# A change to a kernel

A Trainium2 kernel in raw Bass. Each change is traced through the code before it is run; then its result is given, and at the end why.

## The inputs

From the reference program:

~~~python
kernel_name = 'mk_seq_postln_d1_jaxref_r8_4a6538'
_drawn_inputs = setup_inputs
def setup_inputs(seed: int=0):
    np.random.seed(seed)
    _w = jnp.asarray
    def _L0_attn_setup():
        import jax, jax.numpy as jnp
        import numpy as np
        D_MODEL = 128
        NUM_HEADS = 16
        HEAD_DIM = D_MODEL // NUM_HEADS
        MAX_SEQ_LEN = 256
        def _rope_tables(seq_len, head_dim):
            inv_freq = 1.0 / 10000.0 ** (jnp.arange(0, head_dim, 2, dtype=jnp.float32) / head_dim)
            pos = jnp.arange(seq_len, dtype=jnp.float32)
            freqs = jnp.einsum('i,j->ij', pos, inv_freq)
            return (jnp.cos(freqs), jnp.sin(freqs))
        def _apply_rope(x, cos_half, sin_half):
            x_even = x[..., ::2]
            x_odd = x[..., 1::2]
            rot_even = x_even * cos_half - x_odd * sin_half
            rot_odd = x_even * sin_half + x_odd * cos_half
            return jnp.stack([rot_even, rot_odd], axis=-1).reshape(x.shape)
        key = jax.random.key(seed)
        ks = jax.random.split(key, 9)
        B, S = (2, 256)
        glorot = lambda k: jax.random.normal(k, (D_MODEL, D_MODEL), dtype=jnp.float32) * (1.0 / np.sqrt(D_MODEL))
        return {'x': jax.random.normal(ks[0], (B, S, D_MODEL), dtype=jnp.float32), 'wq': glorot(ks[1]), 'bq': jnp.zeros((D_MODEL,), jnp.float32), 'wk': glorot(ks[2]), 'bk': jnp.zeros((D_MODEL,), jnp.float32), 'wv': glorot(ks[3]), 'bv': jnp.zeros((D_MODEL,), jnp.float32), 'wo': glorot(ks[4]), 'bo': jnp.zeros((D_MODEL,), jnp.float32)}
    _L0_attn_in = _L0_attn_setup()
    def _L0_ffn_setup():
        import jax, jax.numpy as jnp
        import numpy as np
        H = 128
        E = 8
        B, S = (4, 256)
        key = jax.random.key(seed)
        k1, k2, k3, k4 = jax.random.split(key, 4)
        x = jax.random.normal(k1, (B, S, H), dtype=jnp.float32)
        wg = jax.random.normal(k2, (H, E), dtype=jnp.float32) * 0.02
        W = jax.random.normal(k3, (E, H, H), dtype=jnp.float32) * 0.02
        b = jax.random.normal(k4, (E, H), dtype=jnp.float32) * 0.02
        return {'x': x, 'wg': wg, 'W': W, 'b': b}
    _L0_ffn_in = _L0_ffn_setup()
    _d = {'L0_attn_x': _L0_attn_in['x'], 'L0_attn_wq': _L0_attn_in['wq'], 'L0_attn_bq': _L0_attn_in['bq'], 'L0_attn_wk': _L0_attn_in['wk'], 'L0_attn_bk': _L0_attn_in['bk'], 'L0_attn_wv': _L0_attn_in['wv'], 'L0_attn_bv': _L0_attn_in['bv'], 'L0_attn_wo': _L0_attn_in['wo'], 'L0_attn_bo': _L0_attn_in['bo'], 'L0_ffn_wg': _L0_ffn_in['wg'], 'L0_ffn_W': _L0_ffn_in['W'], 'L0_ffn_b': _L0_ffn_in['b']}
    _x0 = _d['L0_attn_x']
    _d['L0_attn_x'] = jax.random.normal(jax.random.fold_in(jax.random.key(seed), 1), (16, 256, 128), dtype=_x0.dtype)
    del _x0
    return _d
def setup_inputs(seed=0):
    import zlib
    import numpy as np
    out = dict(_drawn_inputs(seed))
    spreads = {'L0_attn_bq': (0.0, 0.456),
     'L0_attn_bk': (0.0, 0.573),
     'L0_attn_bv': (0.0, 0.1),
     'L0_attn_bo': (0.0, 0.1)}
    factors = {'L0_ffn_b': 8.0}
    for name, (base, spread) in spreads.items():
        noise = np.random.default_rng([zlib.crc32(name.encode()), seed]).standard_normal(out[name].shape)
        drawn = base * np.exp(spread * noise) if base else spread * noise
        out[name] = jnp.asarray(drawn.astype(out[name].dtype))
    for name, factor in factors.items():
        out[name] = (out[name] * factor).astype(out[name].dtype)
    return out
~~~

## The kernel

This version passes the check below. Parts that the changes do not touch are left out, as marked.

~~~python
import numpy as np
import concourse.bass as bass
from concourse import mybir
from contextlib import ExitStack
B, S, D = 16, 256, 128
H, HD = 16, 8
E = 8
TOK_TILES = S // 128
CAPACITY = B * S // E
PAIRS, PH = 8, 2
BLK = 64
NBLK = S // BLK
TERMS = 6
Q_PARTS, K_PARTS = ((0, 1, 2), (3, 4), (5,)), ((0, 3, 5), (1, 4), (2,))
SCORE_ROWS = PH * HD * TERMS
MAX_ROWS = 3 * (H // 2)
EPS = 1e-5
NEG = -3.0e9
BIG = float(2.0 ** 100)
SCALE = float(1.0 / np.sqrt(np.float32(HD)))
V_PITCH = 128 + PH * HD
V_ROW = PAIRS * V_PITCH
CHUNKS = [((j,), (2 * h, 2 * h + 1)) for j in range(2) for h in range(4)]
CHUNKS += [((2,), (0, 1, 2, 3)), ((2,), (4, 5, 6, 7)), ((3,), tuple(range(PAIRS)))]
NCH = len(CHUNKS)
B_SLOT, PV_SLOT, SLOTS = 2, 3, NCH + 3
EARLY = 2
CONSTS = {}
def _layout():
    at = 0
    for name, w in (("ident", 128), ("before", 128), ("cos", S), ("sin", S), ("mask_a", BLK), ("mask_b", BLK),
                    ("stacked", BLK), ("head_cols", PH * HD), ("head_is", PH), ("tie", E), ("max_sel", H // 2)):
        CONSTS[name] = (at, w)
        at += w
    return at
NCONST = _layout()
def width(j):
    return S - BLK * j
def group_columns(chunk):
    return sum(width(j) for j in chunk[0])
def columns_of(chunk):
    return group_columns(chunk) * len(chunk[1])
def parts_of(chunk):
    blocks, groups = chunk
    return [(j, g, group_columns(chunk) * i + sum(width(b) for b in blocks[:n]))
            for i, g in enumerate(groups) for n, j in enumerate(blocks)]
def layer_kernel(nc, x, wq, bq, wk, bk, wv, bv, wo, bo, wg, W, b, const, expert_rows, out):
    f32, fr, bf = mybir.dt.float32, mybir.dt.float32r, mybir.dt.bfloat16
    ALU, ACT, AX = mybir.AluOpType, mybir.ActivationFunctionType, mybir.AxisListType
# ... lines 50 to 52 left out
    plain = nc.dram_tensor("plain_parts", shape, bf, kind="Internal").ap()
    with ExitStack() as ctx:
        def sb(name, shape, dt=f32):
            return ctx.enter_context(nc.sbuf_tensor(name, shape, dt))
        def pb(name, shape):
            return ctx.enter_context(nc.psum_tensor(name, shape, f32))
        def sem(name):
            return ctx.enter_context(nc.semaphore(name))
        cst = sb("cst", [128, NCONST])
        def C(name, rows=slice(0, 128)):
            at, w = CONSTS[name]
            return cst[rows, at:at + w]
# ... lines 65 to 72 left out
        PR = 3
# ... lines 74 to 83 left out
        ident_bf = sb("ident_bf", [128, 128], bf)
        mask_a_bf, mask_b_bf = sb("mask_a_bf", [128, BLK], bf), sb("mask_b_bf", [128, BLK], bf)
        stacked_bf = sb("stacked_bf", [128, BLK], bf)
        before_bf, ones_bf = sb("before_bf", [128, 128], bf), sb("ones_bf", [128, 128], bf)
        zero = sb("zero", [128, 1])
# ... lines 89 to 95 left out
        v_rows = sb("v_rows", [128, 2, 128])
        q_diag = [sb(f"q_diag{p}", [128, PAIRS, NBLK, PH, BLK], bf) for p in range(2)]
        k_plain = [sb(f"k_plain{p}", [128, PAIRS, S], bf) for p in range(2)]
        row_max = sb("row_max", [128, NBLK, PAIRS])
        max_wide, max_rest = sb("max_wide", [128, NBLK, H]), sb("max_rest", [128, NBLK, H])
        max_parts = sb("max_parts", [128, NBLK, 64], bf)
        max_rows = sb("max_rows", [2 * MAX_ROWS, S], bf)
        v_diag = [sb(f"v_diag{p}", [128, NBLK, V_ROW]) for p in range(2)]
        k_diag = [sb(f"k_diag{p}", [128, PAIRS, NBLK, PH, BLK], bf) for p in range(2)]
        q_plain = [sb(f"q_plain{p}", [128, PAIRS, S], bf) for p in range(2)]
        weighted, sums = sb("weighted", [128, S]), sb("sums", [128, S])
        inv_den = sb("inv_den", [128, S])
        attn = sb("attn", [128, S])
        x_res, x_bias = sb("x_res", [128, 2, 128]), sb("x_bias", [128, 2, 128])
        z1, x1, z2 = sb("z1", [128, 2, 128]), sb("x1", [128, 2, 128]), sb("z2", [128, 2, 128])
        y_sel, y_out = sb("y_sel", [128, 2, 128]), sb("y_out", [128, 2, 128])
        st1, mv1, rs1 = sb("st1", [128, 2, 6]), sb("mv1", [128, 2, 2]), sb("rs1", [128, 2])
        st2, mv2, rs2 = sb("st2", [128, 2, 6]), sb("mv2", [128, 2, 2]), sb("rs2", [128, 2])
        x1t_hi, x1t_lo = sb("x1t_hi", [128, S], fr), sb("x1t_lo", [128, S], fr)
        logits = sb("logits", [128, 2, E])
        top, below, e_gate = sb("top", [128, 2]), sb("below", [128, 2, E]), sb("e_gate", [128, 2, E])
        e_sum, gate = sb("e_sum", [128, 2]), sb("gate", [128, 2])
        rank, first = sb("rank", [128, 2, E]), sb("first", [128, 2])
        chosen, chosen_f = sb("chosen", [128, 2, E], bf), sb("chosen_f", [128, 2, E])
        seen = sb("seen", [128, E], bf)
        kept, n_kept, gate_kept = sb("kept", [128, 2, E]), sb("n_kept", [128, 2]), sb("gate_kept", [128, 2])
        route = sb("route", [128, S], fr)
        ps_a = [pb(f"ps_a{i}", [128, 512]) for i in range(2)]
        ps_b = [pb(f"ps_b{i}", [128, 512]) for i in range(2)]
        ps_pv = pb("ps_pv", [128, 2, S])
        ps_m = pb("ps_m", [128, 2, 512])
        ps_n = pb("ps_n", [128, 512])
        ps_log = ps_n[:, 0:4 * E].rearrange("p (t w e) -> p t w e", t=2, w=2)
        ps_loc = ps_n[:, 32:32 + 2 * E].rearrange("p (t e) -> p t e", t=2)
        ps_route = ps_n[0:E, 64:64 + S]
        names = []
        names += """w_loaded late_loaded tables_loaded x_loaded res_loaded parts_written
                    aops_loaded0 aops_loaded1 bops_loaded0 bops_loaded1 maxrows_loaded stored""".split()
        names += """start_dve start_pool start_act swapped w_split bias_ps bias_done late_dve late_pe""".split()
        names += """xt_ready xh_done xl_done qk_ready roped rot_done""".split()
        names += """rot1_done rest_done rot2_done rot3_done""".split()
        names += """a_ready a_taken widened parted ex_ready maxrows_done v_ready vrows_done v_done""".split()
        names += """b_ready exp_done pv_ready""".split()
        names += """pv_copied sums_copied den_done normed xb_done y_ready z1_done st1_done mv1_done ve1_done
                    rs1_done x1_done""".split()
        names += """x1t_ready x1h_done x1l_done logits_ready logits_done top_done below_done egate_done gate_sum
                    gate_done rank_done first_done chosen_done seen_done loc_ready route_done nkept_done gk_done
                    moe_ready moe_taken""".split()
        names += """z2_done st2_done mv2_done ve2_done rs2_done out_done""".split()
        s_ = {name: sem(name) for name in names}
        def after(eng, name, t, per=1, k=0):
            n = t * per + k
            if isinstance(n, int):
                n = min(n, B * per)
                if n <= 0:
                    return
            eng.wait_ge(s_[name], n)
        def parts_free(eng, a):
            after(eng, "parts_written", a, PARTS_WRITTEN)
        def of_seq(v, t):
            return v[t] if isinstance(t, int) else v[bass.ds(t, 1)].squeeze(0)
        def diag_block(t, g, j):
            return t[:, g, j, :, :].rearrange("p h r -> p (h r)")
        def diag_rows(t, hl):
            n = HD * TERMS
            return t[n * hl:n * hl + n, :, :, hl, :].rearrange("p g j r -> p (g j) r")
        def head_rows(parts, hl):
            return parts[hl].rearrange("d t g (j r) -> (d t) (g j) r", r=BLK)
        def max_part(i):
            return max_parts[:, :, 0:2 * MAX_ROWS].rearrange("p j (half t m) -> p j half t m", half=2, t=3)[:, :, :, i, :]
        def by_half(t):
            return t[:, :, :].rearrange("p j (half m) -> p j half m", half=2)
        def is_step(s, which):
            return isinstance(s, int) and s == which
        def has(t):
            return not isinstance(t, int) or 0 <= t < B
        def maxima_at(slot, a, b):
            if slot < NCH - EARLY:
                return (b, slot + EARLY) if has(b) else (None, 0)
            if slot >= SLOTS - EARLY:
                return (a, slot - (SLOTS - EARLY)) if has(a) else (None, 0)
            return None, 0
        block = ctx.enter_context(nc.Block())
        def all_steps(eng, step):
            for s in range(-2, 3):
                step(s, s % 2, lambda o: (s + o) // 2)
            with eng.Fori(0, (B - 6) // 2) as u:
                for k in range(2):
                    step(u * 2 + (3 + k), (3 + k) % 2, lambda o: u + (3 + k + o) // 2)
            for s in range(B - 3, B + 2):
                step(s, s % 2, lambda o: (s + o) // 2)
        W_LOADED, LATE_LOADED = 7 * 16, 5 * 16
        PARTS_WRITTEN, OPS_LOADED = 2 * TERMS * 16, (1 + PH) * 16
        @block.sync
        def _(sp):
# ... lines 191 to 203 left out
            def step(s, p, half):
# ... lines 205 to 212 left out
                if has(a):
                    def write(src, part, done):
                        after(sp, done, a, 1, 1)
                        sp.nop(nofuse=True)
                        for qk, taus in ((0, Q_PARTS[part]), (1, K_PARTS[part])):
                            for tau in taus:
                                sp.dma_start(of_seq(plain, a)[qk, :, :, tau].rearrange("h d g x -> (h d) (g x)"),
                                             src[:, qk, :]).then_inc(s_["parts_written"], 16)
# ... lines 221 to 245 left out
        def _(pool):
            def inverse_deviation(mv, rs, n, d):
                after(pool, f"mv{n}_done", d, 2, 2)
                pool.nop(nofuse=True)
                pool.tensor_scalar(rs[:, :], mv[:, :, 1], EPS, None, ALU.add).then_inc(s_[f"ve{n}_done"], 1)
                after(pool, f"ve{n}_done", d, 1, 1)
                pool.tensor_tensor(rs[:, :], rs[:, :], minus_half[:, :], ALU.pow).then_inc(s_[f"rs{n}_done"], 1)
            def output(e):
                inverse_deviation(mv2, rs2, 2, e)
                after(pool, "rs2_done", e, 1, 1)
                after(pool, "stored", e, 16)
                pool.nop(nofuse=True)
                for t in range(2):
                    last = pool.tensor_scalar(y_out[:, t, :], z2[:, t, :], mv2[:, t, 0:1], rs2[:, t:t + 1],
                                              ALU.subtract, ALU.mult)
                last.then_inc(s_["out_done"], 1)
                after(pool, "out_done", e, 1, 1)
                pool.nop(nofuse=True)
                pool.dma_start(of_seq(out_t, e), y_out[:, :, :]).then_inc(s_["stored"], 16)
            def words(v):
                return v.bitcast(f32)
# ... lines 267 to 273 left out
            def start_late():
                pool.memset(words(q_diag[1][:, :, :, :, :].rearrange("p g j h r -> p (g j h r)")), 0.0)
                pool.memset(words(k_plain[1][:, :, :].rearrange("p g x -> p (g x)")), 0.0).then_inc(s_["start_pool"], 1)
                pool.memset(seen[:, :], 0.0)
                pool.memset(words(k_diag[1][:, :, :, :, :].rearrange("p g j h r -> p (g j h r)")), 0.0)
                pool.memset(words(q_plain[1][:, :, :].rearrange("p g x -> p (g x)")), 0.0).then_inc(s_["start_pool"], 1)
            def step(s, p, half):
# ... lines 281 to 292 left out
                if has(b):
# ... lines 294 to 297 left out
                    after(pool, "rot3_done", b + 1, 1, 1)
                    pool.nop(nofuse=True)
                    for jj in range(2):
                        for hl in range(PH):
                            dst = v_diag[p][BLK * hl:BLK * hl + BLK, jj:NBLK:2, :].rearrange("p t (g c) -> p t g c", c=V_PITCH)
                            src = v_rows[BLK * jj:BLK * jj + BLK, :, :].rearrange("p t (g c) -> p t g c", g=PAIRS)
                            last = pool.tensor_copy(dst[:, :, :, HD * hl:HD * hl + HD], src[:, :, :, HD * hl:HD * hl + HD])
                    last.then_inc(s_["v_done"], 1)
# ... lines 306 to 311 left out
                if has(n):
# ... lines 313 to 316 left out
                    after(pool, "rest_done", n, 1, 1)
                    pool.nop(nofuse=True)
                    pool.tensor_copy(rot_2[:, :, :], rot_rest[:, :, :]).then_inc(s_["rot2_done"], 1)
                    after(pool, "rot2_done", n, 1, 1)
# ... lines 321 to 328 left out
        def _(act):
            def mark_heads(p):
                act.wait_ge(s_["tables_loaded"], 16)
                act.wait_ge(s_["start_pool"], 2 + 2 * p)
                rows = slice(SCORE_ROWS, SCORE_ROWS + MAX_ROWS)
                for g in range(PAIRS):
                    at = PH * (g % 4)
                    last = act.activation(k_diag[p][rows, g, :, :, :],
                                          C("max_sel", rows)[:, at:at + PH].unsqueeze(1).unsqueeze(3)
                                          .broadcast_to([MAX_ROWS, NBLK, PH, BLK]), ACT.Copy)
                last.then_inc(s_["start_act"], 1)
            def copy_pairs(to, at):
                act.activation(to[0:64, :], ps_pv[64 * at:64 * at + 64, 0, :], ACT.Copy)
                return act.activation(to[64:128, :], ps_pv[64 - 64 * at:128 - 64 * at, 1, :], ACT.Copy)
            act.wait_ge(s_["start_dve"], 1)
            act.activation(v_diag[1][:, :, :], zero[:, :].unsqueeze(2).broadcast_to([128, NBLK, V_ROW]), ACT.Copy)\
                .then_inc(s_["start_act"], 1)
            def step(s, p, half):
                n, a, b, c, d = s + 2, s + 1, s, s - 1, s - 2
                for slot in range(SLOTS):
                    k = slot - B_SLOT
                    if has(c) and 0 <= k < NCH:
                        cols = columns_of(CHUNKS[k])
                        after(act, "b_ready", c, NCH, k + 1)
                        after(act, "pv_ready", c, NCH, k + 1 - PR)
                        act.activation(probs[:, k % PR, 0:cols], ps_b[k % 2][:, 0:cols], ACT.Exp, scale=SCALE)\
                            .then_inc(s_["exp_done"], 1)
                    if slot == 0 and has(d):
                        copy_pairs(weighted, 0).then_inc(s_["pv_copied"], 1)
                    if slot == 7 and has(d):
                        after(act, "x1t_ready", d, 1, 1)
                        act.activation(x1t_hi[:, :], ps_n[:, 0:S], ACT.Copy).then_inc(s_["x1h_done"], 1)
                    if slot == 7 and has(n):
                        after(act, "xt_ready", n, 1, 1)
                        after(act, "v_ready", n - 2, 1, 1)
                        act.activation(xt_hi[p][:, :], ps_m[:, 1, 0:S], ACT.Copy).then_inc(s_["xh_done"], 1)
                    if slot == 8 and has(b):
                        after(act, "v_ready", b, 1, 1)
                        after(act, "v_done", b)
                        act.activation(v_rows[:, :, :], ps_m[:, 0, 0:256].rearrange("p (t c) -> p t c", t=2), ACT.Copy)\
                            .then_inc(s_["vrows_done"], 1)
                    if slot == 6 and (is_step(s, -1) or is_step(s, 0)):
                        mark_heads(a)
                    if slot == 11 and has(b):
                        after(act, "ex_ready", b, 1, 1)
                        after(act, "maxrows_loaded", b, 2 * 16)
                        for jj in range(2):
                            last = act.activation(max_rows[:, :].rearrange("m (i jj r) -> m jj i r", i=2, jj=2)[:, jj],
                                                  ps_n[64 * jj:64 * jj + 2 * MAX_ROWS, 0:2 * BLK]
                                                  .rearrange("m (i r) -> m i r", i=2), ACT.Copy)
                        last.then_inc(s_["maxrows_done"], 1)
                        after(act, "maxrows_done", b, 1, 1)
                        after(act, "pv_ready", b - 2, NCH, NCH)
                        for half_at in range(2):
                            act.dma_start(q_plain[p][SCORE_ROWS:SCORE_ROWS + MAX_ROWS, 4 * half_at:4 * half_at + 4, :],
                                          max_rows[MAX_ROWS * half_at:MAX_ROWS * half_at + MAX_ROWS, :].unsqueeze(1)
                                          .broadcast_to([MAX_ROWS, 4, S])).then_inc(s_["maxrows_loaded"], 16)
                    if slot == 13 and has(c):
                        after(act, "pv_ready", c, NCH, NCH)
                        after(act, "normed", c)
                        copy_pairs(sums, 1).then_inc(s_["sums_copied"], 1)
                    if slot == 11 and has(n):
                        after(act, "rot_done", n, 1, 1)
                        parts_free(act, n)
                        act.activation(rot_1[:, :, :], rot[:, :, :], ACT.Copy).then_inc(s_["rot1_done"], 1)
                    if slot == 10 and has(d):
                        after(act, "below_done", d, 1, 1)
                        act.activation(e_gate[:, :, :], below[:, :, :], ACT.Exp).then_inc(s_["egate_done"], 1)
            all_steps(act, step)
        @block.vector
        def _(dve):
            dve.memset(zero[:, :], 0.0).then_inc(s_["start_dve"], 1)
            dve.memset(one[:, :], 1.0)
            dve.memset(v_diag[0][:, :, :], 0.0).then_inc(s_["start_dve"], 1)
            dve.wait_ge(s_["w_loaded"], W_LOADED)
            for i in (0, 2):
                for t, rows in ((w_in, 128), (bias_rows, 1)):
                    src, dst = (t[0:rows, i + o, :].rearrange("p (m two) -> p m two", two=2) for o in (0, 1))
                    dve.tensor_scalar(dst[:, :, 0], src[:, :, 1], -1.0, None, ALU.mult)
                    last = dve.tensor_copy(dst[:, :, 1], src[:, :, 0])
            last.then_inc(s_["swapped"], 1)
            def as_drawn(v):
                return v.rearrange("p (g h d) -> p g h d", g=PAIRS, h=PH)
            def group_last(v):
                return v.rearrange("p (h d g) -> p g h d", g=PAIRS, h=PH)
# ... lines 414 to 426 left out
            dve.wait_ge(s_["bias_ps"], 1)
            dve.tensor_copy(bias_cols[:, :], ps_n[:, 0:5]).then_inc(s_["bias_done"], 1)
            dve.wait_ge(s_["bias_done"], 1)
            def start_late():
                dve.tensor_copy(bv_wide[:, :], bias_cols[:, 4:5].broadcast_to([128, 128])).then_inc(s_["late_dve"], 1)
                dve.wait_ge(s_["late_pe"], 1)
                turned_w = ps_m[:, :, :].rearrange("p a (e f) -> p (a e) f", e=4)
                dve.tensor_copy(we_hi[:, :, :], turned_w).then_inc(s_["late_dve"], 1)
                dve.wait_ge(s_["late_dve"], 2)
                dve.tensor_tensor(we_lo[:, :, :], turned_w, we_hi[:, :, :].bitcast(f32), ALU.subtract)\
                    .then_inc(s_["late_dve"], 1)
                dve.wait_ge(s_["late_pe"], 2)
                dve.tensor_copy(out_bias[:, :], ps_n[:, 0:128]).then_inc(s_["late_dve"], 1)
                dve.tensor_copy(ident_bf[:, :], C("ident"))
                dve.tensor_copy(mask_a_bf[:, :], C("mask_a"))
                dve.tensor_copy(mask_b_bf[:, :], C("mask_b"))
                dve.tensor_copy(stacked_bf[:, :], C("stacked"))
                dve.tensor_copy(before_bf[:, :], C("before"))
                dve.memset(ones_bf[:, :], 1.0)
                dve.memset(route[:, :].bitcast(f32), 1.0)
                dve.wait_ge(s_["late_loaded"], LATE_LOADED)
                dve.tensor_copy(wg_parts[:, 0, :], wg_in[:, :])
                dve.wait_ge(s_["start_pool"], 2)
                dve.tensor_copy(route_rows[0:E, :], rows_in[:, :])
                dve.tensor_copy(route_rows[32:33, :], b_row[:, :]).then_inc(s_["late_dve"], 1)
                dve.wait_ge(s_["late_dve"], 5)
                dve.tensor_tensor(route_rows[64:65, :], b_row[:, :], route_rows[32:33, :].bitcast(f32), ALU.subtract)
                dve.tensor_tensor(wg_parts[:, 1, :], wg_in[:, :], wg_parts[:, 0, :].bitcast(f32), ALU.subtract)\
                    .then_inc(s_["late_dve"], 1)
                dve.wait_ge(s_["start_dve"], 2)
                dve.wait_ge(s_["start_act"], 1)
                for p in range(2):
                    wide = v_diag[p][:, :, :].rearrange("p t (g c) -> p t g c", c=V_PITCH)
                    ones_of = C("head_cols").unsqueeze(1).unsqueeze(1).broadcast_to([128, NBLK, 4, PH * HD])
                    dve.tensor_copy(wide[:, :, 0:4, 64:80], ones_of)
                    last = dve.tensor_copy(wide[:, :, 3:7, 80:96], ones_of)
                last.then_inc(s_["late_dve"], 1)
            def norm_stats(z, st, mv, n, d):
                after(dve, f"z{n}_done", d, 1, 1)
                for t in range(2):
                    dve.bn_stats(st[:, t, :], z[:, t, :]).then_inc(s_[f"st{n}_done"], 1)
                for t in range(2):
                    after(dve, f"st{n}_done", d, 2, t + 1)
                    dve.nop(nofuse=True)
                    dve.bn_aggr(mv[:, t, :], st[:, t, :]).then_inc(s_[f"mv{n}_done"], 1)
            def add_experts(e):
                after(dve, "out_done", e)
                for t in range(2):
                    after(dve, "moe_taken", e, 2, t + 1)
                    after(dve, "gk_done", e, 1, 1)
                    last = dve.scalar_tensor_tensor(out=z2[:, t, :], in0=y_sel[:, t, :], scalar=gate_kept[:, t:t + 1],
                                                    in1=x1[:, t, :], op0=ALU.mult, op1=ALU.add)
                last.then_inc(s_["z2_done"], 1)
            def select(d, t):
                after(dve, "moe_ready", d, 2, t + 1)
                dve.tensor_reduce(y_sel[:, t, :], ps_m[:, :, :].rearrange("p a (e f) -> p f (a e)", e=4),
                                  AX.X, ALU.max).then_inc(s_["moe_taken"], 1)
            def step(s, p, half):
                n, a, b, c, d, e = s + 2, s + 1, s, s - 1, s - 2, s - 3
                for slot in range(SLOTS):
                    t, k = maxima_at(slot, a, b)
                    if t is not None:
                        after(dve, "a_ready", t, NCH, k + 1)
                        if k == 0:
                            after(dve, "widened", t)
                        blocks, groups = CHUNKS[k]
                        scores = ps_a[k % 2][:, 0:columns_of(CHUNKS[k])].rearrange("p (g x) -> p g x", g=len(groups))
                        col = 0
                        for j in blocks:
                            last = dve.tensor_reduce(row_max[:, NBLK - 1 - j, groups[0]:groups[-1] + 1],
                                                     scores[:, :, col:col + width(j)], AX.X, ALU.max)
                            col += width(j)
                        last.then_inc(s_["a_taken"], 1)
                    if slot in (12, 13) and has(d):
                        select(d, slot - 12)
                    if slot in (1, 2) and has(d):
                        after(dve, "sums_copied", d, 1, 1)
                        half_cols = slice(128 * (slot - 1), 128 * slot)
                        dve.reciprocal(inv_den[:, half_cols], sums[:, half_cols]).then_inc(s_["den_done"], 1)
                    if slot == 2 and has(d):
                        after(dve, "pv_copied", d, 1, 1)
                        after(dve, "y_ready", d)
                        after(dve, "den_done", d, 2, 2)
                        dve.tensor_tensor(attn[:, :], weighted[:, :], inv_den[:, :], ALU.mult).then_inc(s_["normed"], 1)
                    if slot == 3 and has(e):
                        add_experts(e)
                    if slot == 4 and has(d):
                        after(dve, "y_ready", d, 1, 1)
                        after(dve, "xb_done", d, 1, 1)
                        dve.tensor_tensor(z1[:, :, :], ps_n[:, 0:2 * 128].rearrange("p (t f) -> p t f", t=2),
                                          x_bias[:, :, :], ALU.add).then_inc(s_["z1_done"], 1)
                        norm_stats(z1, st1, mv1, 1, d)
                    if slot == 5 and has(d):
                        after(dve, "rs1_done", d, 1, 1)
                        for t in range(2):
                            dve.tensor_scalar(x1[:, t, :], z1[:, t, :], mv1[:, t, 0:1], rs1[:, t:t + 1],
                                              ALU.subtract, ALU.mult).then_inc(s_["x1_done"], 1)
                    if slot == 11 and has(e):
                        norm_stats(z2, st2, mv2, 2, e)
                    if slot == 7 and has(d):
                        after(dve, "x1h_done", d, 1, 1)
                        dve.tensor_tensor(x1t_lo[:, :], ps_n[:, 0:S], x1t_hi[:, :].bitcast(f32), ALU.subtract)\
                            .then_inc(s_["x1l_done"], 1)
                    if slot == 8 and has(n):
# ... lines 531 to 533 left out
                    if slot == 9 and has(b):
                        after(dve, "a_taken", b, NCH, NCH)
                        dve.tensor_tensor(max_wide[:, :, :].rearrange("p i (g h) -> p (i g) h", g=PAIRS),
                                          row_max[:, :, :].rearrange("p i g -> p (i g)").unsqueeze(2)
                                          .broadcast_to([128, NBLK * PAIRS, PH]),
                                          C("head_is").unsqueeze(1).broadcast_to([128, NBLK * PAIRS, PH]), ALU.mult)\
                            .then_inc(s_["widened"], 1)
                        after(dve, "widened", b, 1, 1)
                        dve.tensor_copy(max_part(0), by_half(max_wide)).then_inc(s_["parted"], 1)
                        after(dve, "parted", b, 4, 1)
                        dve.tensor_tensor(by_half(max_rest), by_half(max_wide), max_part(0), ALU.subtract)\
                            .then_inc(s_["parted"], 1)
                        after(dve, "parted", b, 4, 2)
                        dve.tensor_copy(max_part(1), by_half(max_rest)).then_inc(s_["parted"], 1)
                        after(dve, "parted", b, 4, 3)
                        dve.tensor_tensor(max_part(2), by_half(max_rest), max_part(1), ALU.subtract)\
                            .then_inc(s_["parted"], 1)
                    if slot == 9 and has(d):
                        after(dve, "logits_ready", d, 1, 1)
# ... lines 553 to 571 left out
                    if slot == 10 and has(d):
                        after(dve, "egate_done", d, 1, 1)
                        dve.tensor_reduce(e_sum[:, :], e_gate[:, :, :], AX.X, ALU.add).then_inc(s_["gate_sum"], 1)
                        after(dve, "gate_sum", d, 1, 1)
                        dve.reciprocal(gate[:, :], e_sum[:, :]).then_inc(s_["gate_done"], 1)
                        after(dve, "loc_ready", d, 1, 1)
                        dve.tensor_scalar(route[0:E, :], ps_route, -1.0, BIG, ALU.add, ALU.mult)
                        dve.scalar_tensor_tensor(out=kept[:, :, :], in0=ps_loc, scalar=float(CAPACITY),
                                                 in1=chosen_f[:, :, :], op0=ALU.is_lt, op1=ALU.mult)\
                            .then_inc(s_["route_done"], 1)
                        after(dve, "route_done", d, 1, 1)
                        dve.tensor_reduce(n_kept[:, :], kept[:, :, :], AX.X, ALU.add).then_inc(s_["nkept_done"], 1)
                        after(dve, "nkept_done", d, 1, 1)
                        dve.tensor_tensor(gate_kept[:, :], n_kept[:, :], gate[:, :], ALU.mult).then_inc(s_["gk_done"], 1)
                    if slot == 10 and has(n):
                        after(dve, "qk_ready", n, 1, 1)
                        for i in range(2):
                            dve.scalar_tensor_tensor(out=rot_c[:, i, :], in0=ps_m[:, 0, S * i:S * i + S],
                                                     scalar=bias_cols[:, 2 * i:2 * i + 1], in1=C("cos"),
                                                     op0=ALU.add, op1=ALU.mult)
                            last = dve.scalar_tensor_tensor(out=rot_s[:, i, :], in0=ps_m[:, 1, S * i:S * i + S],
                                                            scalar=bias_cols[:, 2 * i + 1:2 * i + 2], in1=C("sin"),
                                                            op0=ALU.add, op1=ALU.mult)
                        last.then_inc(s_["roped"], 1)
                        after(dve, "roped", n, 1, 1)
                        after(dve, "rot3_done", n)
                        dve.tensor_tensor(rot[:, :, :], rot_c[:, :, :], rot_s[:, :, :], ALU.add).then_inc(s_["rot_done"], 1)
                    if slot == 10 and is_step(s, -2):
                        start_late()
            all_steps(dve, step)
            add_experts(B - 1)
            norm_stats(z2, st2, mv2, 2, B - 1)
        @block.tensor
        def _(pe):
            pe.wait_ge(s_["swapped"], 2)
            for i in range(5):
                row = bias_turned[0:1, i, :] if i < 4 else bias_rows[0:1, 4, :]
                mm = pe.matmul(ps_n[:, i:i + 1], row, one[0:1, 0:1], start=(i == 0), stop=True,
                               skip_group_check=True)
            mm.then_inc(s_["bias_ps"], 1)
            pe.wait_ge(s_["bias_done"], 1)
            pe.wait_ge(s_["tables_loaded"], 16)
            def start_late():
                pe.wait_ge(s_["late_loaded"], LATE_LOADED)
                pe.wait_ge(s_["roped"], 1)
                for e in range(E):
                    mm = pe.transpose(ps_m[:, e // 4, 128 * (e % 4):128 * (e % 4) + 128], w_exp[:, e, :], C("ident"))
                mm.then_inc(s_["late_pe"], 1)
                pe.wait_ge(s_["late_dve"], 1)
                pe.matmul(ps_n[:, 0:128], bv_wide[:, :], wo_in[:, :], start=True, stop=False)
                pe.matmul(ps_n[:, 0:128], one[0:1, :], bias_rows[0:1, 5, :], start=False, stop=True).then_inc(s_["late_pe"], 1)
                pe.wait_ge(s_["late_dve"], 4)
            def three(out, st, mv, start, stop):
                (sh, sl), (mh, ml) = st, mv
                pe.matmul(out, sh, mh, start=start, stop=False, skip_group_check=True)
                pe.matmul(out, sh, ml, start=False, stop=False, skip_group_check=True)
                return pe.matmul(out, sl, mh, start=False, stop=stop, skip_group_check=True)
            def experts(d, n, t):
                if t == 0:
                    if has(n):
                        after(pe, "roped", n, 1, 1)
                    else:
                        after(pe, "vrows_done", d + 2, 1, 1)
                else:
                    after(pe, "moe_taken", d, 2, 1)
                for h in range(2):
                    o = ps_m[:, h, :].rearrange("p (e f) -> p e f", e=4)
                    tok = slice(128 * t, 128 * t + 128)
                    three(o, (x1t_hi[:, tok], x1t_lo[:, tok]), (we_hi[:, 4 * h:4 * h + 4, :], we_lo[:, 4 * h:4 * h + 4, :]),
                          True, False)
                    if h == 0:
                        after(pe, "route_done", d, 1, 1)
                    mm = pe.matmul(ps_m[:, h, :], route[:, tok], route_rows[:, 512 * h:512 * h + 512],
                                   start=False, stop=True, skip_group_check=True)
                mm.then_inc(s_["moe_ready"], 1)
            def masks(dst, chunk, rows, at_end):
                blocks, groups = chunk
                at = width(blocks[0]) - BLK if at_end else 0
                v = dst[:, 0:columns_of(chunk)].rearrange("p (g x) -> p g x", g=len(groups))[:, :, at:at + BLK]
                rows = rows[:, :].unsqueeze(1).broadcast_to([128, len(groups), BLK])
                return pe.matmul(v, ident_bf[:, :], rows, start=False, stop=True, skip_group_check=True)
            def step(s, p, half):
                n, a, b, c, d = s + 2, s + 1, s, s - 1, s - 2
                q = 1 - p
                for slot in range(SLOTS):
                    k = slot - B_SLOT
                    if has(c) and 0 <= k < NCH:
                        if k == 0:
                            after(pe, f"bops_loaded{q}", half(-1), OPS_LOADED, OPS_LOADED)
                            if is_step(s, 1):
                                pe.wait_ge(s_["start_act"], 3)
                            after(pe, "maxrows_loaded", c, 2 * 16, 2 * 16)
                        after(pe, "exp_done", c, NCH, k - 1)
                        for i, (j, g, col) in enumerate(parts_of(CHUNKS[k])):
                            pe.matmul(ps_b[k % 2][:, col:col + width(j)], diag_block(k_diag[q], g, j),
                                      q_plain[q][:, g, BLK * j:S], start=(i == 0), stop=False, skip_group_check=True)
                        masks(ps_b[k % 2], CHUNKS[k], mask_b_bf, False).then_inc(s_["b_ready"], 1)
                    t, k = maxima_at(slot, a, b)
                    if t is not None:
                        at = p if t is b else q
                        if k == 0:
                            after(pe, f"aops_loaded{at}", half(0 if t is b else 1), OPS_LOADED, OPS_LOADED)
                        after(pe, "a_taken", t, NCH, max(k - 1, 0))
                        for i, (j, g, col) in enumerate(parts_of(CHUNKS[k])):
                            pe.matmul(ps_a[k % 2][:, col:col + width(j)], diag_block(q_diag[at], g, NBLK - 1 - j),
                                      k_plain[at][:, g, 0:width(j)], start=(i == 0), stop=False, skip_group_check=True)
                        masks(ps_a[k % 2], CHUNKS[k], mask_a_bf, True).then_inc(s_["a_ready"], 1)
                    if slot == 13 and has(d):
                        experts(d, n, 1)
                    if slot == 11 and has(b):
                        after(pe, "parted", b, 4, 4)
                        if has(d):
                            after(pe, "route_done", d, 1, 1)
                        for i in range(NBLK // 2):
                            mm = pe.matmul(ps_n[:, BLK * i:BLK * i + BLK],
                                           max_parts[:, 2 * i:2 * i + 2, :].rearrange("p i m -> p (i m)"), stacked_bf[:, :],
                                           start=(i == 0), stop=True, skip_group_check=True)
                        mm.then_inc(s_["ex_ready"], 1)
                    if slot == 12 and has(d):
                        experts(d, n, 0)
                    k = slot - PV_SLOT
                    if has(c) and 0 <= k < NCH:
                        after(pe, "exp_done", c, NCH, k + 1)
                        if k == 0:
                            after(pe, "v_done", c, 1, 1)
                            after(pe, "pv_copied", c)
                        for j, g, col in parts_of(CHUNKS[k]):
                            mm = pe.matmul(ps_pv[:, g // 4, BLK * j:S], v_diag[q][:, j, 128 * g:128 * g + 128],
                                           probs[:, k % PR, col:col + width(j)], start=(j == 0 and g == 0),
                                           stop=(k == NCH - 1), skip_group_check=True)
                        mm.then_inc(s_["pv_ready"], 1)
                    if slot == 4 and has(d):
                        after(pe, "normed", d, 1, 1)
                        after(pe, "maxrows_done", b)
                        for t in range(2):
                            mm = pe.matmul(ps_n[:, 128 * t:128 * t + 128], attn[:, 128 * t:128 * t + 128], wo_in[:, :],
                                           start=(t == 0), stop=True, skip_group_check=True)
                        mm.then_inc(s_["y_ready"], 1)
                    if slot == 7 and has(d):
                        after(pe, "x1_done", d, 2, 2)
                        for t in range(2):
                            mm = pe.transpose(ps_n[:, 128 * t:128 * t + 128], x1[:, t, :], C("ident"))
                        mm.then_inc(s_["x1t_ready"], 1)
                    if slot == 6 and has(b):
                        after(pe, "moe_taken", d - 1, 2, 2)
                        for t in range(2):
                            tok = slice(128 * t, 128 * t + 128)
                            mm = three(ps_m[:, 0, tok], (xt_hi[p][:, tok], xt_lo[p][:, tok]),
                                       (w_hi[:, 4, :], w_lo[:, 4, :]), t == 0, t == 1)
                        mm.then_inc(s_["v_ready"], 1)
                    if slot == 6 and has(n):
                        after(pe, "x_loaded", n, 16, 16)
                        after(pe, "moe_taken", d - 1, 2, 2)
                        for t in range(2):
                            mm = pe.transpose(ps_m[:, 1, 128 * t:128 * t + 128], x_in[:, t, :], C("ident"))
                        mm.then_inc(s_["xt_ready"], 1)
                    if slot == 9 and has(n):
                        after(pe, "xl_done", n, 1, 1)
# ... lines 730 to 733 left out
                        for i in range(2):
                            for o in range(2):
                                mm = three(ps_m[:, o, S * i:S * i + S], (w_hi[:, 2 * i + o, :], w_lo[:, 2 * i + o, :]),
                                           (xt_hi[p][:, :], xt_lo[p][:, :]), i == 0, i == 1)
                        mm.then_inc(s_["qk_ready"], 1)
                    if slot == 10 and is_step(s, -2):
                        start_late()
                    if slot == 11 and is_step(s, -1):
                        pe.wait_ge(s_["late_dve"], 7)
                    if slot == 8 and has(d):
                        after(pe, "x1l_done", d, 1, 1)
                        for t in range(2):
                            for i, xa in enumerate((x1t_hi, x1t_lo)):
                                mm = pe.matmul(ps_log[:, t], xa[:, 128 * t:128 * t + 128], wg_parts[:, :, :],
                                               start=(t == 0 and i == 0), stop=(i == 1), skip_group_check=True)
                        mm.then_inc(s_["logits_ready"], 1)
                    if slot == 10 and has(d):
                        after(pe, "chosen_done", d, 1, 1)
                        after(pe, "seen_done", d, 2)
                        pe.matmul(ps_loc, before_bf[:, :], chosen[:, :, :], start=True, stop=False, skip_group_check=True)
                        pe.matmul(ps_loc, ones_bf[:, :], seen[:, :].unsqueeze(1).broadcast_to([128, 2, E]),
                                  start=False, stop=False, skip_group_check=True)
                        pe.matmul(ps_loc[:, 1, :], ones_bf[:, :], chosen[:, 0, :], start=False, stop=True,
                                  skip_group_check=True)
                        for t in range(2):
                            mm = pe.transpose(ps_route[:, 128 * t:128 * t + 128], chosen_f[:, t, :], C("ident"))
                        mm.then_inc(s_["loc_ready"], 1)
            all_steps(pe, step)
def constants():
    c = np.zeros((128, NCONST), np.float32)
    def put(name, v, rows=slice(0, 128)):
        at, w = CONSTS[name]
        c[rows, at:at + w] = v
# ... lines 767 to 773 left out
    put("sin", np.sin(freqs[rows].astype(np.float64)))
    r, col = p % BLK, np.arange(BLK)
    put("mask_a", np.where(col[None, :] > r[:, None], NEG, 0.0))
    put("mask_b", np.where(col[None, :] < r[:, None], NEG, 0.0))
    put("stacked", r[:, None] == col[None, :])
    put("head_cols", (p[:, None] // BLK) == (np.arange(PH * HD)[None, :] // HD))
    put("head_is", (p[:, None] // BLK) == np.arange(PH)[None, :])
    put("tie", (E - np.arange(E))[None, :])
    put("max_sel", -((np.arange(MAX_ROWS)[:, None] % (H // 2)) == np.arange(H // 2)[None, :]).astype(np.float32),
        slice(SCORE_ROWS, SCORE_ROWS + MAX_ROWS))
    sel = np.repeat(np.eye(E, dtype=np.float32), 128, axis=1)
    return c, sel
_INS = ['L0_attn_x', 'L0_attn_wq', 'L0_attn_bq', 'L0_attn_wk', 'L0_attn_bk', 'L0_attn_wv', 'L0_attn_bv', 'L0_attn_wo',
        'L0_attn_bo', 'L0_ffn_wg', 'L0_ffn_W', 'L0_ffn_b']
def kernel(**inputs):
# ... lines 789 to 799 left out
    for name, a in arrays.items():
        args.append(nc.dram_tensor(name, a.shape, _mybir.dt.from_np(a.dtype), kind="ExternalInput").ap())
    args.append(nc.dram_tensor("out_0_dram", (B, S, D), _mybir.dt.float32, kind="ExternalOutput").ap())
# ... lines 803 to 806 left out
~~~

## The check

Each version is built for the chip and then run in the instruction-level simulator with its race detector on. The run must end, and the outputs must be finite and agree with the reference within bounds. A version can fail by a data race, a semaphore race, a deadlock, NaN or inf, wrong values, a read of memory that it has not written, or a refusal by the build. The simulator fills memory that was never written with NaN and refuses most reads of bytes that still belong to an earlier tile. The race detector takes semaphore waits and drains, with what follows from them, as order. Queue order serves between TensorE's matmuls and transposes, except in the row-tile case below; on another engine it does not order a compute instruction's write after an earlier compute instruction's read, whatever the distance. It also counts as data races, when nothing orders them, two engines on one PSUM bank and 32-partition quadrant, reads included; two matmuls from different row tiles of one tiling mode into one bank and quadrant; and two Pool instructions in which different Q7 cores both read or both write the same 16 partitions, the cores being counted from each operand's start partition. A wait on an engine's compute instruction covers its earlier compute instructions. Most reads of SBUF or PSUM bytes last written under another tensor's name are refused, padding included.

## Change 1, to the kernel above

~~~diff
--- before.py
+++ after.py
@@ -127,6 +127,7 @@
         ps_n = pb("ps_n", [128, 512])
         ps_log = ps_n[:, 0:4 * E].rearrange("p (t w e) -> p t w e", t=2, w=2)
         ps_loc = ps_n[:, 32:32 + 2 * E].rearrange("p (t e) -> p t e", t=2)
+        ps_max = ps_n[:, 64 + S:64 + S + 2 * BLK]
         ps_route = ps_n[0:E, 64:64 + S]
         names = []
         names += """w_loaded late_loaded tables_loaded x_loaded res_loaded parts_written
@@ -353,8 +354,6 @@
                         after(act, "pv_ready", c, NCH, k + 1 - PR)
                         act.activation(probs[:, k % PR, 0:cols], ps_b[k % 2][:, 0:cols], ACT.Exp, scale=SCALE)\
                             .then_inc(s_["exp_done"], 1)
-                    if slot == 0 and has(d):
-                        copy_pairs(weighted, 0).then_inc(s_["pv_copied"], 1)
                     if slot == 7 and has(d):
                         after(act, "x1t_ready", d, 1, 1)
                         act.activation(x1t_hi[:, :], ps_n[:, 0:S], ACT.Copy).then_inc(s_["x1h_done"], 1)
@@ -374,7 +373,7 @@
                         after(act, "maxrows_loaded", b, 2 * 16)
                         for jj in range(2):
                             last = act.activation(max_rows[:, :].rearrange("m (i jj r) -> m jj i r", i=2, jj=2)[:, jj],
-                                                  ps_n[64 * jj:64 * jj + 2 * MAX_ROWS, 0:2 * BLK]
+                                                  ps_max[64 * jj:64 * jj + 2 * MAX_ROWS, :]
                                                   .rearrange("m (i r) -> m i r", i=2), ACT.Copy)
                         last.then_inc(s_["maxrows_done"], 1)
                         after(act, "maxrows_done", b, 1, 1)
@@ -387,6 +386,7 @@
                         after(act, "pv_ready", c, NCH, NCH)
                         after(act, "normed", c)
                         copy_pairs(sums, 1).then_inc(s_["sums_copied"], 1)
+                        copy_pairs(weighted, 0).then_inc(s_["pv_copied"], 1)
                     if slot == 11 and has(n):
                         after(act, "rot_done", n, 1, 1)
                         parts_free(act, n)
@@ -497,16 +497,18 @@
                                                      scores[:, :, col:col + width(j)], AX.X, ALU.max)
                             col += width(j)
                         last.then_inc(s_["a_taken"], 1)
-                    if slot in (12, 13) and has(d):
-                        select(d, slot - 12)
-                    if slot in (1, 2) and has(d):
-                        after(dve, "sums_copied", d, 1, 1)
-                        half_cols = slice(128 * (slot - 1), 128 * slot)
-                        dve.reciprocal(inv_den[:, half_cols], sums[:, half_cols]).then_inc(s_["den_done"], 1)
-                    if slot == 2 and has(d):
-                        after(dve, "pv_copied", d, 1, 1)
-                        after(dve, "y_ready", d)
-                        after(dve, "den_done", d, 2, 2)
+                    if slot == 12 and has(d):
+                        select(d, 0)
+                    if slot == 1 and has(e):
+                        select(e, 1)
+                    if slot == 13 and has(c):
+                        after(dve, "sums_copied", c, 1, 1)
+                        for half_at in range(2):
+                            half_cols = slice(128 * half_at, 128 * half_at + 128)
+                            dve.reciprocal(inv_den[:, half_cols], sums[:, half_cols]).then_inc(s_["den_done"], 1)
+                        after(dve, "pv_copied", c, 1, 1)
+                        after(dve, "y_ready", c)
+                        after(dve, "den_done", c, 2, 2)
                         dve.tensor_tensor(attn[:, :], weighted[:, :], inv_den[:, :], ALU.mult).then_inc(s_["normed"], 1)
                     if slot == 3 and has(e):
                         add_experts(e)
@@ -599,6 +601,7 @@
                     if slot == 10 and is_step(s, -2):
                         start_late()
             all_steps(dve, step)
+            select(B - 1, 1)
             add_experts(B - 1)
             norm_stats(z2, st2, mv2, 2, B - 1)
         @block.tensor
@@ -676,14 +679,10 @@
                             pe.matmul(ps_a[k % 2][:, col:col + width(j)], diag_block(q_diag[at], g, NBLK - 1 - j),
                                       k_plain[at][:, g, 0:width(j)], start=(i == 0), stop=False, skip_group_check=True)
                         masks(ps_a[k % 2], CHUNKS[k], mask_a_bf, True).then_inc(s_["a_ready"], 1)
-                    if slot == 13 and has(d):
-                        experts(d, n, 1)
                     if slot == 11 and has(b):
                         after(pe, "parted", b, 4, 4)
-                        if has(d):
-                            after(pe, "route_done", d, 1, 1)
                         for i in range(NBLK // 2):
-                            mm = pe.matmul(ps_n[:, BLK * i:BLK * i + BLK],
+                            mm = pe.matmul(ps_max[:, BLK * i:BLK * i + BLK],
                                            max_parts[:, 2 * i:2 * i + 2, :].rearrange("p i m -> p (i m)"), stacked_bf[:, :],
                                            start=(i == 0), stop=True, skip_group_check=True)
                         mm.then_inc(s_["ex_ready"], 1)
@@ -700,6 +699,8 @@
                                            probs[:, k % PR, col:col + width(j)], start=(j == 0 and g == 0),
                                            stop=(k == NCH - 1), skip_group_check=True)
                         mm.then_inc(s_["pv_ready"], 1)
+                    if slot == 13 and has(d):
+                        experts(d, n, 1)
                     if slot == 4 and has(d):
                         after(pe, "normed", d, 1, 1)
                         after(pe, "maxrows_done", b)
~~~

### Trace

1. The hunks, in order.
- H1: new view `ps_max = ps_n[:, 320:448]` (64 + 256 = 320, width 2·64 = 128), in the single bank of `ps_n`.
- H2: ScalarE's slot-0 `copy_pairs(weighted, 0)` for d is removed (`ps_pv`, `weighted`, `pv_copied`).
- H3: ScalarE's slot-11 copy into `max_rows` reads `ps_max` instead of `ps_n[..., 0:128]`.
- H4: `copy_pairs(weighted, 0)` is added at slot 13 for c, behind the `sums` copy.
- H5: VectorE: `select(d, 0)` at slot 12, `select(e, 1)` at slot 1; reciprocals and the `attn` product move to slot 13 for c (`sums_copied`, `pv_copied`, `y_ready`, `den_done`, `normed`).
- H6: `select(B - 1, 1)` is added after the loop.
- H7: TensorE: `experts(d, n, 1)` leaves its early place in slot 13; `after(pe, "route_done", d, 1, 1)` is removed from slot 11; the slot-11 matmuls write `ps_max`.
- H8: `experts(d, n, 1)` is placed after the slot-13 PV matmuls.

Parts of the step functions are left out (lines 531 to 533, 553 to 571, 730 to 733 among them); nothing below rests on their content.

2. The layout of `ps_n` (H1). `ps_n` is `[128, 512]` fp32, 2048 bytes per partition, one bank. Columns: `ps_log` 0:32, `ps_loc` 32:48, `ps_route` 64:320 on partitions 0:8, `ps_max` 320:448. The ranges are disjoint and 448 ≤ 512. No space grows. The output `ps_max[:, 64i:64i+64]` has M = 2·64 = 128, so it covers all four quadrants. Both i = 0 and i = 1 are written before `ex_ready`, and ScalarE reads only after `after(act, "ex_ready", b, 1, 1)`, so the 128 columns read are written. `start=(i == 0)` clears the bank's bits, so i = 1 overwrites at 384:448; the values are right.

3. The removed wait (H7). The question: can the slot-11 matmuls into `ps_max` run while VectorE reads the same bank?
- VectorE slot 10, for d: `after(dve, "loc_ready", d, 1, 1)`, then `dve.tensor_scalar(route[0:E, :], ps_route, ...)` and `dve.scalar_tensor_tensor(out=kept..., in0=ps_loc, ...)`, which increments `route_done`. The first read is quadrant 0, the second all four quadrants.
- TensorE slot 10 ends with the transposes that increment `loc_ready`. Then slot 11 follows.
- First step with both b and d: s = 2, b = 2, d = 0, c = 1, n = 4. TensorE's waits in slot 11 before the `ps_max` matmuls are these:
  - k = 11 − 2 = 9: `exp_done` ≥ 1·11 + 8 = 19. This is ScalarE's Exp of chunk 7, issued at its slot 9, which waited on `b_ready` and `pv_ready`, both TensorE counts.
  - `maxima_at(11, ...)`: NCH = 8 + 3 = 11, SLOTS = 14; 11 is neither below 9 nor at least 12, so there is no `a_taken` wait.
  - `parted` ≥ 2·4 + 4 = 12. VectorE increments it at slot 9, ahead of its slot-10 reads.
- So TensorE knows VectorE only up to slot 9 (`parted`, and possibly `chosen_done`; this and GpSimd's `seen_done` it awaits before `loc_ready`, and they therefore precede the reads). Nothing puts the reads before the matmuls.
- The other direction: VectorE's reads wait on `loc_ready` = 1, incremented by an instruction earlier than the slot-11 matmuls. Nothing puts the matmuls before the reads.
- The Trainium skill, page "PSUM — Partial Sum Buffer", states that a different address in the same bank and quadrant still collides, and that PSUM must be guarded by bank and quadrant, not by address. Disjoint columns therefore do not replace the wait.
- The next `route_done` wait on TensorE is in `experts(d, n, 0)` at slot 12, after the matmuls.

Finding: TensorE's write to columns 320:448 and VectorE's reads of columns 32:48 and 64:320 are unordered in one bank and quadrant, at every s from 2 to 15. At s = 0 and 1 `has(d)` is false and no such read exists.

4. ScalarE's read of `ps_max` (H3). It waits on `ex_ready` ≥ b + 1 and `maxrows_loaded`. Formerly `ex_ready` followed `route_done` through TensorE's wait. Now it does not, and ScalarE's latest knowledge of VectorE is `below_done` (slot 10 wait), which precedes `egate_done` and the route reads. ScalarE reading partitions 0:48 and 64:112 and VectorE reading `ps_loc` are a second unordered pair, reads included, in the same steps.

5. The `weighted` copy (H2, H4).
- Read of `ps_pv`: `pv_ready` ≥ 11c + 11 precedes both copies; the last PV chunk is k = 10 at slot 13.
- Overwrite of `ps_pv`: the next sequence's k = 0 waits `after(pe, "pv_copied", c)`; for sequence 1 that is ≥ 1, given by sequence 0's copy, and it covers the `sums` copy too.
- Overwrite of `weighted` and `sums`: `after(act, "normed", c)` ≥ c, incremented by the product that read `weighted` for c − 1.
- c reaches 15 at s = 16, so the count ends at 16 as before. The removed block carried no wait.

6. The normalisation at slot 13 (H5). For c = 0 (s = 1): `sums_copied` ≥ 1, `pv_copied` ≥ 1, `y_ready` ≥ 0 skipped, `den_done` ≥ 2. For c = 5 (s = 6): `y_ready` ≥ 5, given at slot 4 of the same step for d = 4. The write to `inv_den` follows the earlier product through `normed` → ScalarE → `sums_copied`. TensorE consumes `normed` ≥ d + 1 at slot 4 of the next step. All ordered.

7. The selects and experts (H5, H6, H8). Can the new order lock?
- Step s, TensorE: slot 12 `experts(d, n, 0)`, `moe_ready` = 2d + 1; slot 13 PV, then `experts(d, n, 1)` waiting `moe_taken` ≥ 2d + 1, from VectorE slot 12. PV needs only ScalarE's Exp, so VectorE's slot-13 wait on `sums_copied` is met.
- Step s + 1, VectorE slot 1: `select(e, 1)` waits `moe_ready` ≥ 2e + 2, from the previous step. `add_experts(e)` at slot 3 waits `moe_taken` ≥ 2e + 2, behind it in order.
- TensorE slot 6 waits `moe_taken` ≥ 2(d − 1) + 2 before writing `ps_m`; `select(e, 1)` gives it at slot 1.
- Last trip: s = 17 has d = 15, e = 14; `select(15, 1)` comes from H6, and `moe_taken` ends at 32.
- x1t_hi, written by ScalarE at slot 7, follows `experts(d − 1, n, 1)` through `x1t_ready`. No cycle appears.

8. Weighing. Steps 5 to 7 close on named waits, and the values are unchanged. Steps 3 and 4 leave two engines on the bank of `ps_n` with no wait between them. The detector goes by waits, not timing, so the missing order is present on every schedule. The first report should come at s = 2, between the matmul into `ps_max` and VectorE's read of `ps_route` or `ps_loc`: a PSUM bank conflict counted as a data race.

Verdict before the run: it fails with a data race (chance of passing: 4 in 100).

### Result

The version failed with a data race.

~~~text
PsumBankConflict: PSUM bank conflict (core 0): DVE READ(ps_n) and the earlier PE WRITE(ps_n) both use PSUM bank 7, partitions 0-31, and nothing orders them: the earlier instruction is PE instruction #376 and engine DVE is only synchronized with PE instructions through #369.
Prior Instruction I-3070 :  PE Matmult out=[dt.float32@ps_n_set+384:[[512, 128], [1, 64]]] in=[dt.bfloat16@stacked_bf_set:[[64, 128], [1, 64]], dt.bfloat16@max_parts_set+128:[[256, 128], [1, 128]]] start_tensor_calc=False stop_tensor_calc=True tile_size=(128, 128) tile_position=(0, 0)  update:S[ex_ready]++1
Current Instruction I-1760 : DVE TensorScalarPtr wait:S[loc_ready]>=1 out=[dt.float32r@route_set:[[256, 8], [1, 256]]] in=[dt.float32@ps_n_set+64:[[512, 8], [1, 256]], -1, 1267650600228229400000000000000] op0=AluOpType.add reverse0=False op1=AluOpType.mult reverse1=False apply_transpose=False is_tensor_scalar_addr=False is_scalar_tensor_tensor=False is_tensor_tensor_scan=False negate_second_output=False 
~~~

## Trying a fix

Step 3 found it: I-3070 is the i = 1 matmul into `ps_max` (column 384), I-1760 the `ps_route` read behind `loc_ready` >= 1; DVE knows PE only through #369, not #376. A repair must supply `route_done` before the slot-11 matmuls, which also closes step 4's pair.

~~~diff
--- before.py
+++ after.py
@@ -682,4 +682,6 @@
                     if slot == 11 and has(b):
                         after(pe, "parted", b, 4, 4)
+                        if has(d):
+                            after(pe, "route_done", d, 1, 1)
                         for i in range(NBLK // 2):
                             mm = pe.matmul(ps_max[:, BLK * i:BLK * i + BLK],
~~~

With the wait back, VectorE's slot-10 reads precede both `ps_max` matmuls, and ScalarE inherits that order through `ex_ready`. No lock should arise: `route_done` needs `egate_done` and `loc_ready`, both from slot 10, ahead of slot 11 on their engines. The moved copies, selects and experts keep their waits. The small risk is a second fault in the moved normalisation or selects against left-out lines. Chance of passing: 93 in 100.

The patched version passed the check.

The run confirms that the restored wait clears the reported conflict and that no second fault showed; the patched version was not run on a chip. It cures the fault, since `route_done` follows both VectorE reads. The try's "must supply `route_done`" is too strict: a wait for a later VectorE count of the same sequence, such as `gk_done`, would also put the reads first. It gives up the overlap of the `ps_max` matmuls with VectorE's slot-10 reads. `ps_a`, `ps_b`, `ps_pv`, `ps_m` and `ps_n` fill the eight banks, so no free bank was left for `ps_max`.

## Why change 1 failed

The rule that decides the case comes from the check and from the Trainium skill, page "PSUM — Partial Sum Buffer": two engines on one bank and quadrant with nothing to order them can collide even at different addresses. Before the change, `after(pe, "route_done", d, 1, 1)` in slot 11 put VectorE's slot-10 reads of `ps_n` before TensorE's slot-11 matmuls into it.

On a chip (not run), an overlap in time would raise the collision error, status 1004, and could corrupt the read.

The trace in hindsight. Steps 3 and 8 hold and decided the case. The result settles step 8's open choice: the reported read is `ps_route`, not `ps_loc`, and `loc_ready` ≥ 1 confirms d = 0, s = 2. Step 4's "latest knowledge of VectorE is `below_done`" rests on left-out lines, against step 1's "nothing below rests on their content": `ex_ready` also carries `chosen_done` and, from d = 1 on, `seen_done`, whose increments are not printed. At d = 0 the `seen_done` count is 0 and `after` skips the wait, so step 3's remark that TensorE awaits it does not apply at s = 2; the finding does not need it. The ScalarE pair of step 4 was not reported before the repair. The patched version keeps the moves examined in steps 5 to 7, and it passed.

To carry over. When a change moves a matmul output to free columns of a shared PSUM tensor and drops a wait on that ground, check whether the columns stay in the same bank and quadrant as another engine's reads or writes. If they do, trace whether any remaining semaphore still orders the two engines.
